# A change to a kernel

A Trainium2 kernel in raw Bass. Each change is traced through the code before it is run; then its result is given, and at the end why.

## The inputs

The reference program's inputs, by name, type and shape:

~~~text
x: float32 [3125, 256]
src: int32 [100000]
dst: int32 [100000]
edge_weight: float32 [100000]
L0_gnn_wq: float32 [256, 256]
L0_gnn_bq: float32 [256]
L0_gnn_wk: float32 [256, 256]
L0_gnn_bk: float32 [256]
L0_gnn_wv: float32 [256, 256]
L0_gnn_bv: float32 [256]
L0_gnn_ws: float32 [256, 256]
L0_gnn_bs: float32 [256]
L0_gnn_we: float32 [1, 1]
L0_gnn_be: float32 [1]
L0_gnn_g1: float32 [256]
L0_gnn_b1: float32 [256]
L0_gnn_g2: float32 [256]
L0_gnn_b2: float32 [256]
L0_gnn_w_ff1: float32 [256, 512]
L0_gnn_b_ff1: float32 [512]
L0_gnn_w_ff2: float32 [512, 256]
L0_gnn_b_ff2: float32 [256]
L0_ffn_router_w: float32 [32, 256]
L0_ffn_router_b: float32 [32]
L0_ffn_W1: float32 [32, 256, 64]
L0_ffn_b1: float32 [32, 64]
L0_ffn_W2: float32 [32, 64, 256]
L0_ffn_b2: float32 [32, 256]
~~~

## The kernel

This version passes the check below. Parts that the changes do not touch are left out, as marked.

~~~python
import concourse.bass as bass
from concourse import mybir
from contextlib import ExitStack
F32 = mybir.dt.float32
F32R = mybir.dt.float32r
BF16 = mybir.dt.bfloat16
I32 = mybir.dt.int32
U32 = mybir.dt.uint32
ALU = mybir.AluOpType
ACT = mybir.ActivationFunctionType
AX = mybir.AxisListType.X
N, D, E = 3125, 256, 100000
FF = 2 * D
NEXP, HID = 32, 64
# ... lines 15 to 17 left out
P = 128
TILE = 125
# ... lines 20 to 26 stand in the diff
NC = PP * PC
SPAN = SUB * CHUNK
PS = PC // SUB
NS = PP * PS
WIN = 5
NW = N // WIN
STEPS = -(-E // SPAN) + NW - 1
GROUP = 2
GC = GROUP * SUB
LOADG = 8
BODY = 2 * LOADG
NG = -(-STEPS // (BODY * GROUP)) * BODY
# ... lines 39 to 46 stand in the diff
MAGIC = 12582912.0
# ... lines 48 to 57 stand in the diff
        self.eng, self.sem, self.per, self.base, self.n = eng, sem, per, 0, 0
    def begin(self, t):
        self.base, self.n = t * self.per, 0
    def end(self):
        assert self.n == self.per, (self.n, self.per)
    def __call__(self, ins, mark=None):
        ins.then_inc(self.sem, 1)
        self.n += 1
        self.eng.wait_ge(self.sem, self.base + self.n)
        if mark is not None:
            self.eng.sem_inc(mark, 1)
def gnn_moe(nc, x, src, dst, edge_weight, wq, bq, wk, bk, wv, bv, ws, bs, we, be, g1, b1, g2, b2,
            w_ff1, b_ff1, w_ff2, b_ff2, router_w, router_b, W1, eb1, W2, eb2, out):
    ctx = ExitStack()
    with ctx:
        def sb(name, shape, dt=F32):
            return ctx.enter_context(nc.sbuf_tensor(name, shape, dt))
        def sem(name):
            return ctx.enter_context(nc.semaphore(name))
        def sem2(name):
            return [sem(name + "0"), sem(name + "1")]
        edge_tab = nc.dram_tensor("edge_tab", [NC, TABW], F32)
        term_rows = nc.dram_tensor("term_rows", [3, SLOTS * SUB, CHUNK], BF16)
# ... lines 81 to 93 stand in the diff
        dist_line = sb("dist_line", [1, DIST, LO], BF16)
        dist_rhs = sb("dist_rhs", [DIST, LO], BF16)
        before = sb("before", [P, P])
# ... lines 97 to 109 left out
        for nm, src_ap, n in (("bv", bv, D), ("bs", bs, D), ("g1", g1, D), ("b1", b1, D), ("g2", g2, D),
                              ("b2", b2, D), ("bf2", b_ff2, D), ("rb", router_b, NEXP), ("be", be, 1),
# ... lines 112 to 126 stand in the diff
            at[0] += cols
            assert at[0] <= ARENA, at[0]
            return arena[0:rows_, at[0] - cols:at[0]]
        step_space = at[0]
        w_e, neg_e = view(EROW, PP), view(EROW + 1, PP)
        F_e, B_e, t_e, dstf = (view(EROW, PP) for _ in range(4))
        di, si = view(EROW, PP).bitcast(I32), view(EROW, PP).bitcast(I32)
        srcf, hi_e, sq_e, sqh_e = F_e, neg_e, w_e, B_e
        edges_only = at[0]
        tab_e = view(PC * TABW, PP).rearrange("p (k c) -> p k c", k=PC)
        codes_o, vals_o = tab_e[:, :, 0:CHUNK], tab_e[:, :, CHUNK:2 * CHUNK]
        terms_o = tab_e[:, :, 2 * CHUNK:TABW].bitcast(BF16).rearrange("p k (c e) -> p k c e", c=3)
# ... lines 139 to 147 stand in the diff
        e_diag = diag_flat[0:PP, NS:NS + 4 * PP]
        diag_c, diag_e = s_diag.rearrange("p (b e) -> p b e", b=PS), e_diag.rearrange("p (b e) -> p b e", b=4)
        c_row = view(SLOTS)
        code_tab, nval_tab = (tables[:, i * SLOTS * SUB:(i + 1) * SLOTS * SUB] for i in range(2))
        keep_tab = tables[:, 2 * SLOTS * SUB:2 * SLOTS * SUB + SLOTS]
        h = view(2 * D, TILE).rearrange("p (s d) -> p s d", s=2)
# ... lines 154 to 171 stand in the diff
        def two(*shape):
            n = 2
# ... lines 174 to 180 left out
        x1c, xf = two(D), two(D)
        x_all = view(NT * D, TILE).rearrange("p (t d) -> p t d", d=D)
# ... lines 183 to 189 stand in the diff
        ES = 8
        xs, ws_e = (V_buf[:, a:a + ES * n].rearrange("p (s c) -> p s c", s=ES) for a, n in ((0, D), (ES * D, W_ROW + 1)))
        xsT, hid, ys = (view(ES * n).rearrange("p (s c) -> p s c", s=ES) for n in (KH * P, P, D))
# ... lines 193 to 199 left out
        cidx = sb("cidx", [P, SUB, SBLK], U32)
        wneg = sb("wneg", [P, SBLK])
        wcnt = sb("wcnt", [P, NW // TILE])
        wrow = sb("wrow", [P, NW // TILE], U32)
        arow0 = sb("arow0", [P, NT], U32)
        arowf = sb("arowf", [P, NT])
# ... lines 206 to 213 stand in the diff
            small_at[0] += cols
            return wk_sb[0:TILE, 0, small_at[0] - cols:small_at[0]]
        st2, st3 = (small(2 * 6).rearrange("p (s c) -> p s c", s=2) for _ in range(2))
        mv2, mv3 = (small(2 * 2).rearrange("p (s c) -> p s c", s=2) for _ in range(2))
        minus_half = sb("minus_half", [TILE, 1])
# ... lines 219 to 225 stand in the diff
        bank = [ctx.enter_context(nc.psum_tensor(f"bank{i}", [P, 512], F32)) for i in range(8)]
        XLOADS = 5
        (pads_set, dst_in, edges_in, scal_in, kv_params_in, params_in, pool_ord, consts_set, dist_in, ws_set,
         ones_set) = (sem(n) for n in (
            "pads_set", "dst_in", "edges_in", "scal_in", "kv_params_in", "params_in", "pool_ord", "consts_set",
            "dist_in", "ws_set", "ones_set"))
        dve_mark, pool_mark = sem("dve_mark"), sem("pool_mark")
        dve_ord, diag_set, rows_bc, dist_set = sem("dve_ord"), sem("diag_set"), sem("rows_bc"), sem("dist_set")
        guard_set, val_set, tab_stored = sem("guard_set"), sem("val_set"), sem("tab_stored")
# ... lines 235 to 241 stand in the diff
        excluded, xb_set = sem("excluded"), sem("xb_set")
        h_ready, hT_ps, hT_ready, kq_ps, vs_ps, k_ready, q_ready, vs_ready = (sem(n) for n in (
# ... lines 244 to 246 left out
        dist_done, x_ready, y_ready, prod_done, sum_ord, sums_ready = (sem(n) for n in (
            "dist_done", "x_ready", "y_ready", "prod_done", "sum_ord", "sums_ready"))
        stored = [sem(f"stored{q}") for q in range(STAGES)]
        q_in, a_in = sem2("q_in"), sem2("a_in")
        k_hi_set, k_split, q_hi_set, q_split = (sem(n) for n in ("k_hi_set", "k_split", "q_hi_set", "q_split"))
        (gidx_set, s_ready, s_used, nmax_set, e_ready, p_ready, front_ord, tr_ready, pt_ready, attn_done, o_used, back_ord,
         x1_ready) = (sem(n) for n in (
            "gidx_set", "s_ready", "s_used", "nmax_set", "e_ready", "p_ready", "front_ord", "tr_ready", "pt_ready",
            "attn_done", "o_used", "back_ord", "x1_ready"))
        (x1s_set, x1n_set, x1b_set, x2s_set, x2_set) = (sem(n) for n in ("x1s_set", "x1n_set", "x1b_set", "x2s_set", "x2_set"))
        st2_set, mv2_set, rs2_set, st3_set, mv3_set, rs3_set = (sem(n) for n in (
            "st2_set", "mv2_set", "rs2_set", "st3_set", "mv3_set", "rs3_set"))
        (x1c_set, x1T_ps, x1T_set, f1_ps, g_set, f2_ps, y2_used, xf_set, xfc_set, xfT_ps, xfT_set, lg_ps,
         lg_set) = (sem(n) for n in (
            "x1c_set", "x1T_ps", "x1T_set", "f1_ps", "g_set", "f2_ps", "y2_used", "xf_set", "xfc_set", "xfT_ps", "xfT_set",
            "lg_ps", "lg_set"))
        (zeros_set, xs_zeroed, w_made, hot_set, ranks_ps, own_set, pos_set, xs_stored, ones_row, oidx_set, xsT_ps, xsT_set,
         hid_ps, hid_set, o_ps, ys_set, o_set, out_done) = (sem(n) for n in (
            "zeros_set", "xs_zeroed", "w_made", "hot_set", "ranks_ps", "own_set", "pos_set", "xs_stored", "ones_row", "oidx_set",
            "xsT_ps", "xsT_set", "hid_ps", "hid_set", "o_ps", "ys_set", "o_set", "out_done"))
        xs_in, w_in, ys_stored = ([sem(f"{n}{q}") for q in range(ES)] for n in ("xs_in", "w_in", "ys_stored"))
# ... lines 268 to 274 stand in the diff
        edge_tab_v = edge_tab.ap().rearrange("(p k) c -> p k c", k=PC)
        def node_tile(v, t):
            return v[:, bass.ds(t, 1), :].rearrange("p t d -> p (t d)")
# ... lines 278 to 330 left out
        def turns(eng, step):
            def turn(i):
                for j in range(BODY):
                    step(i * BODY + j, j, i)
            turn(0)
            with eng.Fori(1, TURNS - 1) as i:
                turn(i)
            turn(TURNS - 1)
        def wait_from(eng, s, value):
            if not (isinstance(value, int) and value <= 0):
                eng.wait_ge(s, value)
        def product_bank(j):
            return bank[j % 2 + 4 * (j % STAGES // 2)]
# ... lines 344 to 366 left out
        def _(sp):
# ... lines 368 to 373 left out
            for ap, dram, s in ((di, dst, dst_in), (w_e, edge_weight, edges_in), (si, src, edges_in)):
                v = dram[0:whole * EROW].rearrange("(p j) -> p j", j=EROW)
                sp.dma_start(ap[0:cut, 0:EROW], v[0:cut, :]).then_inc(s, 16)
                sp.dma_start(ap[cut:whole, 0:EROW], v[cut:whole, :]).then_inc(s, 16)
                sp.dma_start(ap[whole:whole + 1, 0:E - whole * EROW], dram[whole * EROW:E].unsqueeze(0)).then_inc(s, 16)
            sp.wait_ge(dist_set, 1)
            sp.dma_start(dist_dram.ap().rearrange("c l -> (c l)").unsqueeze(0),
                         dist_line[:, :, :].rearrange("o c l -> o (c l)")).then_inc(dist_in, 16)
# ... lines 382 to 388 left out
            for b in range(WIN):
                sp.dma_start(arow0[b:TILE:WIN, :], spread, allow_slow_non_contiguous=True).then_inc(last_in, 16)
            sp.wait_ge(code_set, 1)
# ... lines 392 to 398 stand in the diff
                                 ).then_inc(terms_stored, 16)
            def load_rows(n, s):
                sp.dma_start(dist_rows[2:DIST, s, :], term_rows.ap().rearrange("c i e -> c (i e)")[
                    :, bass.ds(n * LOADW, LOADW)]).then_inc(rows_in[s], 16)
            sp.wait_ge(terms_stored, 16 * SUB * SBLK)
            load_rows(0, 0)
            load_rows(1, 1)
            def load_q(t, s, u):
                wait_from(sp, q_split, t - 1)
                sp.dma_start(qT[:, s, :, :].rearrange("p k t -> p (k t)"),
                             q_v[:, bass.ds(t, 1), :].rearrange("p t c -> p (t c)")).then_inc(q_in[s], 16)
# ... lines 410 to 414 left out
            def put(g, j, i):
                if j % LOADG == 0:
                    sp.dma_start(xs_dram.ap()[bass.ds((2 * i + j // LOADG) * ZROWS, ZROWS), :],
                                 zeros[0:ZROWS, 0:D]).then_inc(xs_zeroed, 16)
                if j % LOADG == LOADG - 2 and not (isinstance(i, int) and i == TURNS - 1):
                    sp.wait_ge(dist_done, g + 2)
# ... lines 421 to 427 stand in the diff
                for dst_ap, src_ap in w_parts[3 * (t - 2):3 * (t - 1)]:
                    sp.dma_start(dst_ap, src_ap, allow_slow_non_contiguous=True).then_inc(w_made, 16)
# ... lines 430 to 438 left out
            def load_xs(j, s, u):
                wait_from(sp, xsT_ps, j - ES + 1)
                sp.dma_start(xs[:, s, :], node_tile(xs_v, j)).then_inc(xs_in[s], 16)
            def put_ys(j, s, u):
                sp.wait_ge(ys_set, j + 1)
                sp.dma_start(node_tile(ys_v, j), ys[:, s, :]).then_inc(ys_stored[s], 16)
# ... lines 445 to 449 left out
            sp.wait_ge(out_done, 16 * XLOADS)
        @block.gpsimd
        def _(pool):
            nc.gpsimd.memset(ident[:, :], 0.0).then_inc(pool_ord, 1)
# ... lines 454 to 456 left out
            nc.gpsimd.affine_select(out=ident[:, :], in_=ident[:, :], compare_op=ALU.not_equal, fill=1.0, base=0,
                                    pattern=[[-1, P]], channel_multiplier=1).then_inc(consts_set, 1)
# ... lines 459 to 471 stand in the diff
            for k in range(KH):
                d = ws_sb[:, k, k * P:(k + 1) * P]
                nc.gpsimd.tensor_tensor(d, d, ident[:, :], ALU.add).then_inc(ws_set, 1)
            nc.gpsimd.affine_select(out=before[:, :], in_=before[:, :], compare_op=ALU.is_gt, fill=0.0, base=0,
                                    pattern=[[1, P]], channel_multiplier=-1).then_inc(ws_set, 1)
            pool.wait_ge(idx_set, 1)
            pool.wait_ge(tab_stored, 16)
            for b in range(SBLK):
# ... lines 480 to 491 stand in the diff
                pool.wait_ge(stored[q], 16 * (last_group // STAGES + 1))
            def fetch(t, s, u):
                if isinstance(t, int) and t == 2:
                    for q in range(STAGES):
                        pool.wait_ge(stored[q], 16 * (NG // STAGES))
                wait_from(pool, p_ready, t - 1)
                nc.gpsimd.tensor_copy(gidx[0:TILE, s:s + 1], arow[0:TILE, bass.ds(t, 1)]).then_inc(gidx_set, 1)
                pool.wait_ge(gidx_set, t + 1)
                pool.sem_inc(pool_mark, 1)
                nc.gpsimd.indirect_dma_start(
                    A_sb[0:TILE, s, :], None, adj.ap()[0:early_rows if isinstance(t, int) and t < 2 else SLOTS * WIN, :],
                    bass.IndirectOffsetOnAxis(ap=gidx[0:TILE, s:s + 1], axis=0)).then_inc(a_in[s], 16)
            each(pool, fetch)
            def ffn_offset(t, s, u):
                pool.wait_ge(x1c_set, t + 1)
                pool.sem_inc(pool_mark, 1)
# ... lines 508 to 545 left out
            for i in range(XLOADS):
                for t in range(i * NT // XLOADS, (i + 1) * NT // XLOADS):
                    nc.gpsimd.indirect_dma_start(xf_all[:, t, :], None, ys_dram.ap()[:, :],
                                                 bass.IndirectOffsetOnAxis(ap=pos_i[:, t:t + 1], axis=0)).then_inc(gath_in[i], 16)
        @block.scalar
        def _(act):
# ... lines 552 to 558 left out
            act.wait_ge(consts_set, NCONST)
            nc.scalar.mul(bqs_col[:, :], bq_col[:, :], SCALE).then_inc(q_ready, 1)
            act.wait_ge(stats_set, 1)
            def n_norm(t, s, u):
                wait_from(act, hT_ps, t - 1)
                nc.scalar.activation(h[:, s, :], node_tile(V, t), ACT.Identity, bias=nmr[:, bass.ds(t, 1)],
                                     scale=rstd[:, bass.ds(t, 1)]).then_inc(h_ready, 1)
            def n_front(t, s, u):
                act.wait_ge(hT_ps, t + 1)
                wait_from(act, vs_ps, t - 1)
                nc.scalar.copy(hT[:, s, :, :], bank[2 + s][:, 0:KH * TILE].rearrange("p (k t) -> p k t", k=KH)).then_inc(hT_ready, 1)
# ... lines 570 to 576 stand in the diff
                    act.wait_ge(q_ready, 1)
# ... lines 578 to 584 left out
                nc.scalar.copy(node_tile(x1, t), bank[6 + s][0:TILE, D:2 * D]).then_inc(vs_ready, 1)
# ... lines 586 to 599 left out
            for t in range(NT - 3, NT):
# ... lines 601 to 607 stand in the diff
                nc.scalar.mul(steps(nval_tab), ps[:, 1, :, :], -1.0).then_inc(tab_set, 1)
            def query_parts(t, s, u):
                act.wait_ge(q_in[s], 16 * (u + 1))
                wait_from(act, s_ready, len(SCH) * (t - 1))
                nc.scalar.copy(q_hi[:, s, :, :], qT[:, s, :, :]).then_inc(q_hi_set, 1)
            for t in range(2):
                query_parts(t, t, 0)
            act.wait_ge(terms_stored, 16 * SUB * SBLK)
            def columns(g, j, i):
                s, q = j % 2, j % STAGES
                act.wait_ge(dist_done, g + 1)
                wait_from(act, prod_done, g - STAGES + 1)
                for k in range(GC):
                    i = g * GC + k
                    ins = nc.scalar.activation(Ys[:, q, k, :], bank[2 + s][:, k * LO:(k + 1) * LO], ACT.Relu,
                                               scale=nval_tab[:, bass.ds(i, 1)])
                ins.then_inc(y_ready, 1)
            turns(act, columns)
            def exps(t, s, b):
                c, n = SCH[b]
                ins = nc.scalar.activation(Z[0:TILE, s, c:c + n], Z[0:TILE, s, c:c + n], ACT.Exp, bias=nmax[:, s:s + 1])
                if b == len(SCH) - 1:
# ... lines 630 to 637 stand in the diff
                wait_from(act, attn_done, t - 1)
# ... lines 639 to 650 left out
            act.wait_ge(sums_ready, NG)
# ... lines 652 to 700 left out
        def _(dve):
# ... lines 702 to 707 left out
            def rounded(ap, in_ap, mul, add):
                od(V_.tensor_scalar(ap, in_ap, mul, add, ALU.mult, ALU.add))
                od(V_.tensor_scalar_add(ap, ap, MAGIC))
                od(V_.tensor_scalar_add(ap, ap, -MAGIC))
# ... lines 712 to 730 left out
            for part in ((0,), range(1, XLOADS)):
                for i in part:
                    dve.wait_ge(nodes_in[i], 16)
                    for t in range(i * NT // XLOADS, (i + 1) * NT // XLOADS):
                        V_.bn_stats(st_tile(st0, t), node_tile(V, t)).then_inc(dve_ord, 1)
# ... lines 736 to 738 left out
                statistics(st0, t0, t1)
# ... lines 740 to 749 stand in the diff
            od(V_.tensor_copy(fcol[0:PP, :], di[:, 0:EROW:SPAN]))
            rounded(fcol[0:PP, :], fcol[0:PP, :], 1.0 / WIN, 0.5 / WIN - 0.5)
# ... lines 752 to 763 left out
            od(V_.tensor_tensor_scan(B_e[:, ::-1], neg_e[:, 1:EROW + 1][:, ::-1], F_e[:, ::-1], -BIG, ALU.add, ALU.max))
            firsts, lasts = dstf[:, 0:1], dstf[:, EROW - 1:EROW]
            for q, col in enumerate((firsts, lasts, B_e[:, 0:1], B_e[:, EROW - 1:EROW])):
# ... lines 767 to 773 stand in the diff
            segcmp, segval = cmp_o[0:PP, 0:2 * PP], cmp_o[0:PP, 2 * PP:4 * PP]
            for q, col in enumerate((firsts, lasts)):
                od(V_.tensor_scalar(segcmp, bank[1][0:PP, 0:2 * PP], col, -1.0, ALU.is_equal, ALU.add))
# ... lines 777 to 782 left out
            V_.scalar_tensor_tensor(t_e, w_e, SHIFT, B_e, ALU.add, ALU.subtract).then_inc(guard_set, 1)
            dve.wait_ge(guard_set, 1)
            for b in range(SBLK):
                od(V_.tensor_scalar(cmp_s, o_row, step_col[:, b:b + 1], None, ALU.is_le))
                od(V_.tensor_reduce(cnt[:, b:b + 1], cmp_s, AX, ALU.add))
            od(V_.tensor_scalar_add(cnt[:, :], cnt[:, :], -1.0))
            for u in range(SUB):
# ... lines 790 to 801 stand in the diff
            od(V_.tensor_scalar_mul(terms_o[:, :, 1, :], chunked(sqh_e), float(P)))
            V_.scalar_tensor_tensor(terms_o[:, :, 2, :], chunked(sqh_e), -float(P), chunked(sq_e), ALU.mult,
# ... lines 804 to 808 left out
            for b in range(NWB):
                od(V_.tensor_scalar(cmp_s[0:TILE, :], s_row[0:TILE, :], win_col[0:TILE, b:b + 1], None, ALU.is_le))
                od(V_.tensor_reduce(wcnt[0:TILE, b:b + 1], cmp_s[0:TILE, :], AX, ALU.add))
            od(V_.tensor_tensor(wcnt[0:TILE, :], wcnt[0:TILE, :], win_col[0:TILE, :], ALU.add))
# ... lines 813 to 819 stand in the diff
            od(V_.scalar_tensor_tensor(pmod[:, :], pmod[:, :], -float(WIN), step_col[:, 0:1], ALU.mult, ALU.add))
            dve.wait_ge(last_in, 16 * WIN)
# ... lines 822 to 824 left out
            dve.wait_ge(rows_bc, 3)
# ... lines 826 to 829 left out
            V_.tensor_tensor(keep_tab[:, 1:SLOTS], c_row[:, 1:SLOTS], c_row[:, 0:SLOTS - 1],
                             ALU.subtract).then_inc(keep_set, 1)
            dve.wait_ge(keep_set, 1)
            dve.wait_ge(tab_set, SBLK)
            dve.wait_ge(terms_stored, 16 * SUB * SBLK)
            def query_rest(t, s, u):
                dve.wait_ge(q_hi_set, t + 1)
# ... lines 837 to 852 stand in the diff
                wait_from(dve, stored[q], 16 * ((BODY // STAGES) * i + j // STAGES))
                for k in range(GROUP):
                    first = isinstance(g, int) and g == 0 and k == 0
                    if k:
# ... lines 857 to 885 stand in the diff
                for b, (c, n) in enumerate(SCH):
                    dve.wait_ge(s_ready, len(SCH) * t + b + 1)
                    dve.sem_inc(dve_mark, 1)
                    V_.tensor_tensor_reduce(out=Z[0:TILE, s, c:c + n], in0=bank[b % 4][0:TILE, 0:n], in1=Z[0:TILE, s, c:c + n],
                                            scale=1.0, scalar=-BIG, op0=ALU.add, op1=ALU.max,
                                            accum_out=mx[:, b:b + 1]).then_inc(s_used, 1)
                dve.wait_ge(s_used, len(SCH) * (t + 1))
                f_ord(V_.tensor_reduce(mxr[:, :], mx[:, 0:len(SCH)], AX, ALU.max))
                V_.tensor_scalar(nmax[:, s:s + 1], mxr[:, :], -1.0, SHIFT, ALU.mult, ALU.add).then_inc(nmax_set, 1)
# ... lines 895 to 901 stand in the diff
                dve.wait_ge(p_ready, t + 1)
# ... lines 903 to 906 left out
                V_.scalar_tensor_tensor(yt[:, :], bank[6 + s][0:TILE, 0:D], rden[:, s:s + 1], node_tile(x1, t),
                                        ALU.mult, ALU.add).then_inc(o_used, 1)
# ... lines 909 to 912 left out
                dve.sem_inc(x1_ready, 1)
# ... lines 914 to 991 left out
            for q, (t0, n) in enumerate(((0, half), (half, NT - half))):
                ps = bank[2 + q][:, 0:n * NEXP].rearrange("p (t e) -> p e t", e=NEXP)
# ... lines 994 to 1001 left out
            for q, (t0, n) in enumerate(((0, half), (half, NT - half))):
                ps = bank[q][0:TILE, 0:n * NEXP].rearrange("p (t e) -> p t e", e=NEXP)
# ... lines 1004 to 1012 left out
            V_.tensor_scalar(own_row[:, :], own[:, :], float(P), step_col[:, 0:1], ALU.mult, ALU.add).then_inc(own_set, 1)
# ... lines 1014 to 1016 left out
                V_.tensor_scalar_max(ys[:, s, :], bank[j_bank(4, s)][:, 0:D], 0.0).then_inc(ys_set, 1)
# ... lines 1018 to 1024 stand in the diff
            mm = nc.tensor.matmul
            tr = nc.tensor.transpose
            pe.wait_ge(consts_set, NCONST)
# ... lines 1028 to 1037 left out
            def n_back(t, s, u):
# ... lines 1039 to 1049 left out
                for k in range(KH):
                    ins = mm(bank[6 + s][0:TILE, D:2 * D], hT[:, s, k, :], ws_sb[:, k, :], start=(k == 0), stop=(k == KH - 1))
# ... lines 1052 to 1059 stand in the diff
            pe.wait_ge(q_ready, NT + 1)
            pe.wait_ge(vs_ready, NT)
# ... lines 1062 to 1065 left out
            ins.then_inc(rows_bc, 1)
            for b in range(SBLK):
                pe.wait_ge(rel_set, b + 1)
                if b >= 2:
                    pe.wait_ge(tab_set, b - 1)
# ... lines 1071 to 1078 left out
            pe.wait_ge(tab_set, SBLK)
            def distances(g, s, j, loads):
                if j % LOADG == 0:
                    pe.wait_ge(rows_in[j // LOADG], 16 * loads)
# ... lines 1083 to 1089 left out
            def product(g, j, i):
                s = j % 2
                pe.wait_ge(y_ready, g + 1)
                if not (isinstance(i, int) and i == TURNS - 1 and j >= BODY - 2):
# ... lines 1094 to 1100 stand in the diff
            pe.wait_ge(sums_ready, NG)
            pe.wait_ge(k_ready, NT)
            def front(t, s, u):
                pe.wait_ge(q_split, t + 1)
                for b, (c, n) in enumerate(SCH):
                    ahead = len(SCH) - 4
# ... lines 1107 to 1116 stand in the diff
                wait_from(pe, o_used, t - 1)
                pe.wait_ge(p_ready, t + 1)
                def weigh(g):
                    j0, n = TRG[g]
# ... lines 1121 to 1123 left out
                    return ins
                for g, (j0, n) in enumerate(TRG):
# ... lines 1126 to 1132 stand in the diff
                weigh(len(TRG) - 1).then_inc(attn_done, 1)
            skewed(pe, front, back)
            pe.wait_ge(s_used, len(SCH) * NT)
# ... lines 1136 to 1215 left out
~~~

## The check

Each version is built for the chip and then run in the instruction-level simulator with its race detector on. The run must end, and the outputs must be finite and agree with the reference within bounds. A version can fail by a data race, a semaphore race, a deadlock, NaN or inf, wrong values, a read of memory that it has not written, or a refusal by the build. The simulator fills memory that was never written with NaN and refuses most reads of bytes that still belong to an earlier tile.

## Change 1, to the kernel above

~~~diff
--- before.py
+++ after.py
@@ -20,7 +20,7 @@
 NT = N // TILE
 KH = D // P
 CHUNK = 128
-SUB = 2
+SUB = 1
 PC = 8
 PP = 98
 EROW = PC * CHUNK
@@ -39,8 +39,11 @@
 TURNS = NG // BODY
 SLOTS = NG * GROUP
 SBLK = SLOTS // P
-LO = 128
-ROW = NT * LO
+HI, LO = 24, 131
+ROW = HI * LO
+MW = WIN * HI
+KB = 448
+NCOL = 7 * KB
 DIST = 5
 TABW = 2 * CHUNK + 3 * CHUNK // 2
 BIG = 1e30
@@ -48,10 +51,10 @@
 SHIFT = 30.0
 SCALE = float(D) ** -0.5
 MT = (N + NEXP * (P - 1)) // P
-ZROWS = MT * P // (2 * TURNS)
+ZROWS = -(-MT * P // (2 * TURNS * 12)) * 12
 XROW = HID + 1
 W_ROW = KH * HID + D + 1
-SCH = [(c, min(512, ROW - c)) for c in range(0, ROW, 512)]
+SCH = [(c, KB) for c in range(0, NCOL, KB)]
 TRG = [(g, min(4, NT - g)) for g in range(0, NT, 4)]
 class Order:
     def __init__(self, eng, sem, per=None):
@@ -81,13 +84,13 @@
         dist_dram = nc.dram_tensor("dist_dram", [DIST, LO], BF16)
         last_lin = nc.dram_tensor("last_lin", [NW], U32)
         adj = nc.dram_tensor("adj", [SLOTS * WIN, ROW], F32)
-        xs_dram = nc.dram_tensor("xs_dram", [MT * P, D], F32)
+        xs_dram = nc.dram_tensor("xs_dram", [2 * TURNS * ZROWS, D], F32)
         ys_dram = nc.dram_tensor("ys_dram", [MT * P, D], F32)
         w_dram = nc.dram_tensor("w_dram", [NEXP * P, W_ROW], F32)
         q_dram = nc.dram_tensor("q_dram", [NT, P, KH * TILE], F32)
         ident = sb("ident", [P, P])
         ones = sb("ones", [P, P])
-        iota_row = sb("iota_row", [P, P])
+        iota_row = sb("iota_row", [P, LO])
         step_col = sb("step_col", [P, SBLK])
         win_col = sb("win_col", [P, NW // TILE])
         pmod = sb("pmod", [P, 1])
@@ -112,15 +115,15 @@
                               ("we", we.rearrange("a b -> (a b)"), 1)):
             rows[nm] = (sb(nm + "_row", [P, n]), src_ap)
         row = {k: v[0] for k, v in rows.items()}
-        with nc.sbuf_tensor("kT", [P, KH, NT, LO], F32) as kT, nc.sbuf_tensor("tables", [P, KH * ROW], F32) as tables:
+        with nc.sbuf_tensor("kT", [P, KH, NCOL], F32) as kT, nc.sbuf_tensor("tables", [P, KH * NCOL], F32) as tables:
             pass
-        k_lo = sb("k_lo", [P, KH, NT, LO], F32R)
-        k_hi = sb("k_hi", [P, KH, NT, LO], F32R)
+        k_lo = sb("k_lo", [P, KH, NCOL], F32R)
+        k_hi = sb("k_hi", [P, KH, NCOL], F32R)
         q_hi, q_lo = sb("q_hi", [P, 2, KH, TILE], F32R), sb("q_lo", [P, 2, KH, TILE], F32R)
         V_buf = sb("V", [P, NT * D])
         V = V_buf[0:TILE, :].rearrange("p (t d) -> p t d", d=D)
         x1 = sb("x1", [TILE, NT, D])
-        ARENA = 19050
+        ARENA = 19260
         arena = sb("arena", [P, ARENA])
         at = [0]
         def view(cols, rows_=P):
@@ -139,9 +142,9 @@
         edges_end = at[0]
         gath = arena[:, 0:SBLK * SUB * TABW].rearrange("p (b u c) -> p b u c", b=SBLK, u=SUB)
         assert SBLK * SUB * TABW <= edges_only
-        cmp_o = view(4 * P)
-        s_row, o_row, iota_c = view(4 * P), view(4 * P), view(4 * P)
-        cmp_s, s_row, o_row, iota_c = (v[:, 0:NS] for v in (cmp_o, s_row, o_row, iota_c))
+        cmp_o = view(NS)
+        s_row, o_row, iota_c = view(NS), view(NS), view(NS)
+        cmp_s = cmp_o
         diag_flat = view(SBLK * P)
         diag = diag_flat.rearrange("p (b e) -> p b e", b=SBLK)
         s_diag = diag_flat[0:PP, 0:NS]
@@ -154,18 +157,20 @@
         hT, qs = (view(2 * KH * TILE).rearrange("p (s k t) -> p s k t", s=2, k=KH) for _ in range(2))
         at[0] = step_space
         STAGES = 4
-        Xs = view(STAGES * GC * TILE).rearrange("p (s k m) -> p s k m", s=STAGES, k=GC)
+        Xs = view(STAGES * GC * MW).rearrange("p (s k m) -> p s k m", s=STAGES, k=GC)
         Ys = view(STAGES * GC * LO).rearrange("p (s k l) -> p s k l", s=STAGES, k=GC)
         stage = view(STAGES * GROUP * LO).rearrange("p (s k l) -> p s k l", s=STAGES, k=GROUP)
         assert at[0] <= SBLK * SUB * TABW
         at[0] = SBLK * SUB * TABW
+        HELD = LOADG * GC
         LOADW = LOADG * GC * CHUNK
         dist_rows = view(LOADW)[0:DIST, :].bitcast(BF16).rearrange("p (s c) -> p s c", s=2)
         assert at[0] <= edges_end
+        held = view(2 * HELD).rearrange("p (h c) -> p h c", h=2)
         step_end = at[0]
         at[0] = 0
         PT = view(2 * NT * TILE).rearrange("p (s j d) -> p s j d", s=2, j=NT)
-        Z = view(2 * ROW).rearrange("p (s c) -> p s c", s=2)
+        Z = view(2 * NCOL).rearrange("p (s c) -> p s c", s=2)
         A_sb = view(2 * ROW).rearrange("p (s c) -> p s c", s=2)
         assert at[0] - 2 * ROW >= step_end
         at[0] = 0
@@ -183,7 +188,7 @@
         xf_all = x_all
         owner = view(MT * NEXP).rearrange("p (j e) -> p j e", e=NEXP)
         RT = NT * NEXP
-        k_flat = kT[:, :, :, :].rearrange("p k j l -> p (k j l)")
+        k_flat = kT[:, :, :].rearrange("p k c -> p (k c)")
         lg, work, hot, total, upto, fresh = (k_flat[:, i * RT:(i + 1) * RT] for i in range(6))
         by_tile = lambda ap: ap.rearrange("p (t e) -> p t e", e=NEXP)
         by_exp = lambda ap: ap.rearrange("p (e t) -> p e t", t=NT)
@@ -206,8 +211,8 @@
         arow = sb("arow", [P, NT], U32)
         gidx = sb("gidx", [P, 2], U32)
         qT = wq_sb[:, :, :].rearrange("p k n -> p (k n)")[:, 0:2 * KH * TILE].rearrange("p (s k t) -> p s k t", s=2, k=KH)
-        st0 = tables[0:TILE, KH * ROW - 6 * NT:KH * ROW].rearrange("p (t c) -> p t c", c=6)
-        assert 2 * SLOTS * SUB + SLOTS + 7 * NT <= KH * ROW
+        st0 = tables[0:TILE, KH * NCOL - 6 * NT:KH * NCOL].rearrange("p (t c) -> p t c", c=6)
+        assert 2 * SLOTS * SUB + SLOTS + 7 * NT <= KH * NCOL
         st1 = wv_sb[0:TILE, 0, 0:6 * NT].rearrange("p (t c) -> p t c", c=6)
         small_at = [0]
         def small(cols):
@@ -219,7 +224,7 @@
         rs2, rs3 = small(2), small(2)
         mean, rstd = sb("mean", [TILE, NT]), sb("rstd", [TILE, NT])
         var, dif = sb("var", [TILE, NT]), sb("dif", [TILE, NT])
-        nmr = tables[0:TILE, KH * ROW - 7 * NT:KH * ROW - 6 * NT]
+        nmr = tables[0:TILE, KH * NCOL - 7 * NT:KH * NCOL - 6 * NT]
         mx, mxr, nmax, den, rden = (small(n) for n in (8, 1, 2, 2, 2))
         has = small(2)
         yt = ws_sb[0:TILE, 0, :]
@@ -235,7 +240,9 @@
         terms_stored = sem("terms_stored")
         code_set, idx_set, rel_set, tabT_done, tab_set, keep_set = (sem(n) for n in (
             "code_set", "idx_set", "rel_set", "tabT_done", "tab_set", "keep_set"))
-        gath_in = [sem(f"gath_in{b}") for b in range(SBLK)]
+        s_copied, codes_held = sem("s_copied"), sem("codes_held")
+        gath_in = [sem(f"gath_in{b}") for b in range(-(-SBLK // 2))]
+        gathered = [16 * min(2, SBLK - 2 * b) for b in range(-(-SBLK // 2))]
         last_set, last_stored, last_in, arow_set = (sem(n) for n in ("last_set", "last_stored", "last_in", "arow_set"))
         stats_set = sem("stats_set")
         nodes_in = [sem(f"nodes_in{i}") for i in range(XLOADS)]
@@ -268,7 +275,7 @@
         NWB = NW // TILE
         NCONST = 8
         x_t = x.rearrange("(t p) d -> p t d", p=TILE)
-        xs_v, ys_v = (v.ap().rearrange("(j p) d -> p j d", p=P) for v in (xs_dram, ys_dram))
+        xs_v, ys_v = (v.ap()[0:MT * P, :].rearrange("(j p) d -> p j d", p=P) for v in (xs_dram, ys_dram))
         out_t = out.rearrange("(t p) d -> p t d", p=TILE)
         adj_v = adj.ap().rearrange("(s d) (h l) -> (d h) s l", d=WIN, l=LO)
         q_v = q_dram.ap().rearrange("t p c -> p t c")
@@ -392,7 +399,7 @@
             sp.wait_ge(val_set, 1)
             sp.dma_start(edge_tab_v, tab_e[:, :, :]).then_inc(tab_stored, 16)
             for b in range(SBLK):
-                sp.wait_ge(gath_in[b], 16 * SUB)
+                sp.wait_ge(gath_in[b // 2], gathered[b // 2])
                 for u in range(SUB):
                     sp.dma_start(term_rows.ap().rearrange("c (i u) e -> i c u e", u=SUB)[b * P:(b + 1) * P, :, u, :],
                                  gath[:, b, u, 2 * CHUNK:TABW].bitcast(BF16).rearrange("p (c e) -> p c e", c=3)
@@ -421,7 +428,7 @@
                     load_rows(2 * i + j // LOADG + 2, j // LOADG)
                 sp.wait_ge(sums_ready, g + 1)
                 sp.dma_start(adj_v[:, bass.ds(g * GROUP, GROUP), :],
-                             stage[0:TILE, j % STAGES, :, :]).then_inc(stored[j % STAGES], 16)
+                             stage[0:MW, j % STAGES, :, :]).then_inc(stored[j % STAGES], 16)
             turns(sp, put)
             for t in range(2, 4):
                 load_q(t, t % 2, t // 2)
@@ -459,13 +466,13 @@
             nc.gpsimd.memset(ones[:, :], 1.0).then_inc(consts_set, 1)
             nc.gpsimd.iota(iota_c[:, :], [[1, PS], [PS, PP]], base=0, channel_multiplier=0,
                            allow_small_or_imprecise_dtypes=True).then_inc(consts_set, 1)
-            nc.gpsimd.iota(iota_row[:, :], [[1, P]], base=0, channel_multiplier=0,
+            nc.gpsimd.iota(iota_row[:, :], [[1, LO]], base=0, channel_multiplier=0,
                            allow_small_or_imprecise_dtypes=True).then_inc(consts_set, 1)
             nc.gpsimd.iota(step_col[:, :], [[P, SBLK]], base=0, channel_multiplier=1,
                            allow_small_or_imprecise_dtypes=True).then_inc(consts_set, 1)
             nc.gpsimd.iota(win_col[:, :], [[TILE, NWB]], base=0, channel_multiplier=1,
                            allow_small_or_imprecise_dtypes=True).then_inc(consts_set, 1)
-            nc.gpsimd.memset(kT[:, :, :, TILE:LO], 0.0).then_inc(consts_set, 1)
+            nc.gpsimd.memset(kT[:, :, N:NCOL], 0.0).then_inc(consts_set, 1)
             nc.gpsimd.memset(minus_half[:, :], -0.5).then_inc(consts_set, 1)
             pool.wait_ge(kv_params_in, 16 * len(first_params))
             pool.wait_ge(consts_set, NCONST)
@@ -480,12 +487,32 @@
                 for u in range(SUB):
                     nc.gpsimd.indirect_dma_start(
                         gath[:, b, u, :], None, edge_tab.ap()[:, :],
-                        bass.IndirectOffsetOnAxis(ap=cidx[:, u, b:b + 1], axis=0)).then_inc(gath_in[b], 16)
+                        bass.IndirectOffsetOnAxis(ap=cidx[:, u, b:b + 1], axis=0)).then_inc(gath_in[b // 2], 16)
             nc.gpsimd.memset(dist_rows[0:2, :, :], 1.0).then_inc(ones_set, 1)
             pool.wait_ge(arow_set, 1)
             pool.wait_ge(keep_set, 1)
             pool.wait_ge(q_stored[0], 16 * (NT // 2 + 1))
             pool.wait_ge(q_stored[1], 16 * (NT // 2))
+            pool.wait_ge(tab_set, SBLK)
+            pool.wait_ge(terms_stored, 16 * SUB * SBLK)
+            def hold_codes(n, h):
+                nc.gpsimd.tensor_copy(held[:, h, :], code_tab[:, bass.ds(n * HELD, HELD)]).then_inc(codes_held, 1)
+            hold_codes(0, 0)
+            def one_hots(g, j, i):
+                h = j // LOADG
+                if j % LOADG == 0:
+                    pool.wait_ge(codes_held, 2 * i + h + 1)
+                if j % LOADG == 2 and not (isinstance(i, int) and i == TURNS - 1 and h):
+                    wait_from(pool, x_ready, g - 2)
+                    hold_codes(2 * i + h + 1, 1 - h)
+                wait_from(pool, prod_done, g - STAGES + 1)
+                pool.sem_inc(pool_mark, 1)
+                for k in range(GC):
+                    c = j % LOADG * GC + k
+                    ins = nc.gpsimd.tensor_scalar(Xs[:, j % STAGES, k, :], iota_row[:, 0:MW], held[:, h, c:c + 1], None,
+                                                  ALU.is_equal)
+                ins.then_inc(x_ready, 1)
+            turns(pool, one_hots)
             last_group = (2 * TILE // WIN + NS - 2) // GROUP
             early_rows = (last_group + 1) * GROUP * WIN
             for q in range(STAGES):
@@ -570,7 +597,7 @@
             def n_back(t, s, u):
                 act.wait_ge(kq_ps, t + 1)
                 for m in range(KH):
-                    ins = nc.scalar.activation(kT[:, m, bass.ds(t, 1), 0:TILE].rearrange("p a l -> p (a l)"),
+                    ins = nc.scalar.activation(kT[:, m, bass.ds(t * TILE, TILE)],
                                                bank[4 + s][:, m * TILE:(m + 1) * TILE], ACT.Identity, bias=bk_col[:, m:m + 1])
                 ins.then_inc(k_ready, 1)
                 if isinstance(t, int):
@@ -601,7 +628,7 @@
                 step(t, t % 2, t // 2, (t + 1) // 2)
             for b in range(SBLK):
                 act.wait_ge(tabT_done, b + 1)
-                ps = bank[6 + b % 2][:, :].rearrange("p (c u i) -> p c i u", c=2, u=SUB)
+                ps = bank[6 + b % 2][:, 0:2 * SUB * P].rearrange("p (c u i) -> p c i u", c=2, u=SUB)
                 def steps(tab):
                     return tab[:, b * SUB * P:(b + 1) * SUB * P].rearrange("p (i u) -> p i u", u=SUB)
                 nc.scalar.copy(steps(code_tab), ps[:, 0, :, :])
@@ -630,8 +657,7 @@
                     ins.then_inc(e_ready, 1)
             def key_parts(b):
                 c, n = SCH[b]
-                j = slice(c // LO, (c + n) // LO)
-                nc.scalar.copy(k_hi[:, :, j, :], kT[:, :, j, :]).then_inc(k_hi_set, 1)
+                nc.scalar.copy(k_hi[:, :, c:c + n], kT[:, :, c:c + n]).then_inc(k_hi_set, 1)
             def weights(t, s, t_next, u):
                 if not (isinstance(t, int) and t + 2 >= NT):
                     query_parts(t + 2, s, u + 1)
@@ -740,10 +766,11 @@
                 V_.scalar_tensor_tensor(nmr[:, t0:t1], mean[:, t0:t1], -1.0, rstd[:, t0:t1], ALU.mult, ALU.mult).then_inc(stats_set, 1)
             dve.wait_ge(consts_set, NCONST)
             i1 = iota_row[0:1, :]
-            od(V_.tensor_tensor(cmp_o[0:1, 0:P], i1, i1, ALU.mult))
-            rounded(cmp_o[0:1, P:2 * P], cmp_o[0:1, 0:P], 1.0 / P, 0.0)
-            od(V_.tensor_scalar_mul(dist_line[:, 0, :], cmp_o[0:1, P:2 * P], float(P)))
-            od(V_.scalar_tensor_tensor(dist_line[:, 1, :], cmp_o[0:1, 0:P], -1.0, dist_line[:, 0, :], ALU.add, ALU.subtract))
+            lo_sq, lo_sqh = cmp_o[0:1, 0:LO], cmp_o[0:1, LO:2 * LO]
+            od(V_.tensor_tensor(lo_sq, i1, i1, ALU.mult))
+            rounded(lo_sqh, lo_sq, 1.0 / P, 0.0)
+            od(V_.tensor_scalar_mul(dist_line[:, 0, :], lo_sqh, float(P)))
+            od(V_.scalar_tensor_tensor(dist_line[:, 1, :], lo_sq, -1.0, dist_line[:, 0, :], ALU.add, ALU.subtract))
             od(V_.tensor_copy(dist_line[:, 2, :], i1))
             V_.memset(dist_line[:, 3:DIST, :], 1.0).then_inc(dist_set, 1)
             dve.wait_ge(dst_in, 16 * 3)
@@ -767,7 +794,9 @@
                 ins = V_.tensor_scalar(diag_e[:, q, :], ident[0:PP, 0:PP], col, None, ALU.mult)
             ins.then_inc(diag_set, 1)
             dve.wait_ge(rows_bc, 1)
-            od(V_.tensor_copy(s_row, bank[0][:, 0:NS]))
+            od(V_.tensor_copy(s_row[:, 0:512], bank[0][:, 0:512]))
+            od(V_.tensor_copy(s_row[:, 512:NS], bank[1][:, 0:NS - 512]))
+            dve.sem_inc(s_copied, 1)
             od(V_.memset(s_row[:, 0:1], 0.0))
             od(V_.tensor_tensor(o_row, s_row, iota_c, ALU.add))
             dve.wait_ge(rows_bc, 2)
@@ -790,12 +819,12 @@
                 ins = V_.tensor_scalar(cidx[:, u, :], cnt[:, :], float(SUB), float(u), ALU.mult, ALU.add)
             ins.then_inc(idx_set, 1)
             od(V_.tensor_tensor(wneg[:, :], cnt[:, :], step_col[:, :], ALU.subtract))
-            od(V_.tensor_scalar_mul(wneg[:, :], wneg[:, :], float(WIN * NT)))
+            od(V_.tensor_scalar_mul(wneg[:, :], wneg[:, :], float(WIN * HI)))
             chunked = lambda ap: ap.rearrange("p (k e) -> p k e", k=PC)
             od(V_.tensor_copy(srcf, si))
-            rounded(hi_e[:, 0:EROW], srcf, 1.0 / TILE, 0.5 / TILE - 0.5)
-            od(V_.scalar_tensor_tensor(codes_o, chunked(dstf), float(NT), chunked(hi_e[:, 0:EROW]), ALU.mult, ALU.add))
-            od(V_.scalar_tensor_tensor(srcf, hi_e[:, 0:EROW], -float(TILE), srcf, ALU.mult, ALU.add))
+            rounded(hi_e[:, 0:EROW], srcf, 1.0 / LO, 0.5 / LO - 0.5)
+            od(V_.scalar_tensor_tensor(codes_o, chunked(dstf), float(HI), chunked(hi_e[:, 0:EROW]), ALU.mult, ALU.add))
+            od(V_.scalar_tensor_tensor(srcf, hi_e[:, 0:EROW], -float(LO), srcf, ALU.mult, ALU.add))
             od(V_.tensor_scalar_mul(terms_o[:, :, 0, :], chunked(srcf), -2.0))
             od(V_.tensor_tensor(sq_e, srcf, srcf, ALU.mult))
             rounded(sqh_e, sq_e, 1.0 / P, 0.0)
@@ -813,7 +842,7 @@
             od(V_.tensor_scalar(wcnt[0:TILE, :], wcnt[0:TILE, :], -1.0, float(WIN), ALU.add, ALU.mult))
             V_.tensor_copy(wrow[0:TILE, :], wcnt[0:TILE, :]).then_inc(last_set, 1)
             for b in range(SBLK):
-                dve.wait_ge(gath_in[b], 16 * SUB)
+                dve.wait_ge(gath_in[b // 2], gathered[b // 2])
                 codes = gath[:, b, :, 0:CHUNK]
                 V_.tensor_scalar_add(codes, codes, wneg[:, b:b + 1]).then_inc(rel_set, 1)
             rounded(pmod[:, :], step_col[:, 0:1], 1.0 / WIN, 0.5 / WIN - 0.5)
@@ -837,16 +866,6 @@
                 V_.tensor_tensor(q_lo[:, s, :, :], qT[:, s, :, :], q_hi[:, s, :, :].bitcast(F32), ALU.subtract).then_inc(q_split, 1)
             for t in range(2):
                 query_rest(t, t, 0)
-            def one_hot(g, s, k):
-                cols = slice(k * SUB, (k + 1) * SUB)
-                ins = V_.tensor_tensor(Xs[:, s, cols, :], iota_row[:, 0:TILE].unsqueeze(1).to_broadcast([P, SUB, TILE]),
-                                       code_tab[:, bass.ds(g * GC + k * SUB, SUB)].unsqueeze(2).to_broadcast([P, SUB, TILE]),
-                                       ALU.is_equal)
-                if k == GROUP - 1:
-                    ins.then_inc(x_ready, 1)
-            for g in range(STAGES - 1):
-                for k in range(GROUP):
-                    one_hot(g, g, k)
             def sums(g, j, i):
                 q = j % STAGES
                 dve.wait_ge(prod_done, g + 1)
@@ -857,29 +876,27 @@
                         dve.wait_ge(sum_ord, g * (GROUP - 1) + k)
                     elif not first:
                         dve.wait_ge(sums_ready, g)
-                    prev = stage[0:TILE, q, k - 1, :] if k else stage[0:TILE, (q - 1) % STAGES, GROUP - 1, :]
-                    ps = product_bank(j)[0:TILE, k * LO:(k + 1) * LO]
+                    prev = stage[0:MW, q, k - 1, :] if k else stage[0:MW, (q - 1) % STAGES, GROUP - 1, :]
+                    ps = product_bank(j)[0:MW, k * LO:(k + 1) * LO]
                     if first:
-                        ins = V_.tensor_copy(stage[0:TILE, q, k, :], ps)
+                        ins = V_.tensor_copy(stage[0:MW, q, k, :], ps)
                     else:
-                        ins = V_.scalar_tensor_tensor(stage[0:TILE, q, k, :], prev,
-                                                      keep_tab[0:TILE, bass.ds(g * GROUP + k, 1)], ps, ALU.mult, ALU.add)
+                        ins = V_.scalar_tensor_tensor(stage[0:MW, q, k, :], prev,
+                                                      keep_tab[0:MW, bass.ds(g * GROUP + k, 1)], ps, ALU.mult, ALU.add)
                     ins.then_inc(sum_ord if k < GROUP - 1 else sums_ready, 1)
-                    if not (isinstance(i, int) and i == TURNS - 1 and j > BODY - STAGES):
-                        one_hot(g + STAGES - 1, (q - 1) % STAGES, k)
             turns(dve, sums)
             f_ord = Order(dve, front_ord, 1)
             b_ord = Order(dve, back_ord, 6)
             dve.wait_ge(params_in, 16 * len(params))
             def key_rest(b):
                 c, n = SCH[b]
-                j = slice(c // LO, (c + n) // LO)
                 dve.wait_ge(k_hi_set, b + 1)
-                V_.tensor_tensor(k_lo[:, :, j, :], kT[:, :, j, :], k_hi[:, :, j, :].bitcast(F32), ALU.subtract).then_inc(k_split, 1)
+                V_.tensor_tensor(k_lo[:, :, c:c + n], kT[:, :, c:c + n], k_hi[:, :, c:c + n].bitcast(F32),
+                                 ALU.subtract).then_inc(k_split, 1)
             def exclude(t, s, u):
                 dve.wait_ge(a_in[s], 16 * (u + 1))
                 wait_from(dve, tr_ready, len(TRG) * (t - 1))
-                V_.tensor_scalar(Z[0:TILE, s, :], A_sb[0:TILE, s, :], 0.0, -BIG, ALU.is_equal, ALU.mult).then_inc(excluded, 1)
+                V_.tensor_scalar(Z[0:TILE, s, :], A_sb[0:TILE, s, 0:NCOL], 0.0, -BIG, ALU.is_equal, ALU.mult).then_inc(excluded, 1)
             def guard(t, s, u):
                 f_ord.begin(t)
                 dve.wait_ge(excluded, t + 1)
@@ -895,7 +912,7 @@
                 f_ord.end()
             def weigh(t, s, u):
                 dve.wait_ge(e_ready, t + 1)
-                V_.tensor_tensor_reduce(out=Z[0:TILE, s, :], in0=Z[0:TILE, s, :], in1=A_sb[0:TILE, s, :], scale=1.0,
+                V_.tensor_tensor_reduce(out=Z[0:TILE, s, :], in0=Z[0:TILE, s, :], in1=A_sb[0:TILE, s, 0:NCOL], scale=1.0,
                                         scalar=0.0, op0=ALU.mult, op1=ALU.add, accum_out=den[:, s:s + 1]).then_inc(p_ready, 1)
             def back(t, s, u):
                 b_ord.begin(t)
@@ -1018,7 +1035,7 @@
             pipeline(dve, (e_out, 0), n=MT, per=ES)
             for i in range(XLOADS):
                 c = slice(i * NT // XLOADS, (i + 1) * NT // XLOADS)
-                dve.wait_ge(gath_in[i], 16 * (SUB + NT // XLOADS))
+                dve.wait_ge(gath_in[i], gathered[i] + 16 * (NT // XLOADS))
                 V_.tensor_tensor(x1[:, c, :], x1[:, c, :], xf_all[:, c, :], ALU.add).then_inc(o_set, 1)
         @block.tensor
         def _(pe):
@@ -1052,8 +1069,10 @@
                 ins.then_inc(vs_ps, 1)
             def spread():
                 pe.wait_ge(diag_set, 1)
-                mm(bank[0][:, 0:NS], ones[0:PP, :], s_diag, start=True, stop=True).then_inc(rows_bc, 1)
+                mm(bank[0][:, 0:512], ones[0:PP, :], s_diag[:, 0:512], start=True, stop=True)
+                mm(bank[1][:, 0:NS - 512], ones[0:PP, :], s_diag[:, 512:NS], start=True, stop=True).then_inc(rows_bc, 1)
                 pe.wait_ge(diag_set, 2)
+                pe.wait_ge(s_copied, 1)
                 mm(bank[1][:, 0:4 * PP], ones[0:PP, :], e_diag, start=True, stop=True).then_inc(rows_bc, 1)
             skewed(pe, n_front, n_back, pause=spread)
             pe.wait_ge(hT_ready, NT)
@@ -1094,7 +1113,7 @@
                     distances(g + 2, s, (j + 2) % BODY, i + 1 + (j + 2) // BODY)
                 pe.wait_ge(x_ready, g + 1)
                 for k in range(GC):
-                    o = product_bank(j)[0:TILE, k // SUB * LO:(k // SUB + 1) * LO]
+                    o = product_bank(j)[0:MW, k // SUB * LO:(k // SUB + 1) * LO]
                     ins = mm(o, Xs[:, j % STAGES, k, :], Ys[:, j % STAGES, k, :], start=(k % SUB == 0), stop=(k % SUB == SUB - 1))
                 ins.then_inc(prod_done, 1)
             turns(pe, product)
@@ -1107,10 +1126,9 @@
                     wait_from(pe, s_used, len(SCH) * t + (b - 3 if b >= 4 else min(b + 1 - ahead, 0)))
                     if isinstance(t, int) and t == 0:
                         pe.wait_ge(k_split, b + 1)
-                    j = slice(c // LO, (c + n) // LO)
                     parts = [(q, v, k) for k in range(KH) for q, v in ((q_hi, k_hi), (q_hi, k_lo), (q_lo, k_hi))]
                     for i, (q, v, k) in enumerate(parts):
-                        ins = mm(bank[b % 4][0:TILE, 0:n], q[:, s, k, :], v[:, k, j, :].rearrange("p j l -> p (j l)"),
+                        ins = mm(bank[b % 4][0:TILE, 0:n], q[:, s, k, :], v[:, k, c:c + n],
                                  start=(i == 0), stop=(i == len(parts) - 1))
                     ins.then_inc(s_ready, 1)
             def back(t, s, u):
@@ -1126,7 +1144,7 @@
                     wait_from(pe, pt_ready, len(TRG) * t + (g - 1 if g >= 2 else 0))
                     for j in range(n):
                         ins = tr(bank[4 + g % 2][0:TILE, j * TILE:(j + 1) * TILE],
-                                 Z[0:TILE, s, (j0 + j) * LO:(j0 + j) * LO + TILE], ident[0:TILE, 0:TILE])
+                                 Z[0:TILE, s, (j0 + j) * TILE:(j0 + j + 1) * TILE], ident[0:TILE, 0:TILE])
                     ins.then_inc(tr_ready, 1)
                     if g:
                         weigh(g - 1)
~~~

### Trace

1. Hunks in order.
- Constants: SUB 1; HI=24, LO=131, ROW=3144, MW=120, KB=448, NCOL=3136; ZROWS rounded up; seven SCH blocks of 448.
- `xs_dram` height and `iota_row` width.
- `kT`, `tables`, `k_lo`, `k_hi` flat in NCOL; ARENA 19260.
- NS-wide rows; `Xs` 120 wide; new `held`; `Z` NCOL wide.
- `k_flat`, `st0`, `nmr` offsets.
- Semaphores `s_copied`, `codes_held`; `gath_in` paired.
- Stores from 120 partitions; Pool memset of columns N:NCOL.
- One-hots move from DVE to Pool.
- ACT and DVE key slices, the `lo_sq` lines, two-bank `s_row` copy, codes in base HI.
- PE spread over banks 0 and 1, product shape, scores, transposes.

2. Counts. SPAN=128, NC=NS=784, STEPS=782+624=1406, NG=44·16=704, TURNS=44, SLOTS=1408, SBLK=11, GC=2. MT=56, so 7168 rows are needed; ZROWS=7·12=84 and 88·84=7392. The last zero store starts at 87·84=7308 and ends at 7392, the new height.

3. Does the arena fit? Edges: 1024+1025+4·1024+2·1024=8193, plus `tab_e` 3584, gives `edges_end`=11777. Four NS rows add 3136 (14913), `diag_flat` 1408 (16321), `c_row` 1408 (17729), `h` 512, `hT` and `qs` 1000: 19241, within 19260. `e_diag` ends at 784+392=1176, inside 1408. `gath` is 11·448=4928; `Xs`+`Ys`+`stage` is 960+1048+1048=3056, below it from step_space 0. `dist_rows` is 4928..6976, `held` 6976..7008. `PT`+`Z` end at 12522, above step_end, and `A_sb` ends at 18810. `tables` needs 2816+1408+175=4399 of 6272. The arena grows 840 bytes, while the two KH·NCOL tensors shrink 512 each, so SBUF use does not grow materially.

4. Are the bytes under `dist_rows` and `held` dead? They lie in `t_e`, `dstf` and `di`. The old `gath` spanned 0..7168 and was filled after the same `pool.wait_ge(tab_stored, 16)`. The first new write there, the `dist_rows` memset, comes after that wait too; `held` is written later still, after `keep_set`. `Xs` overlays `gath`, whose readers are DVE, the transposes and the term stores. Pool now waits `tab_set` SBLK and `terms_stored` 16·11 before any one-hot, which covers them all.

5. Pool loop. `hold_codes(0, 0)` gives codes_held 1; g=0 waits for 1. At g=2 the x_ready value is 0, so the wait is skipped, and half 1 of `held` has no reader yet; count 2. g=8 waits for 2. At g=10 the wait is x_ready 8: groups 0..7, the last readers of half 0, are done before it is overwritten. Middle, i=20: j=0 waits 41; j=2 waits x_ready 320 and copies codes 41·16.. into half 1; j=8 waits 42. Last turn: j=2 copies n=87, ending at 1408; j=8 waits 88; the final copy is skipped. Total 88, matching.

6. `Xs` reuse: g=4 waits prod_done 1, so group 0's product has finished with slot 0; g=703 waits 700, that is groups 0..699. PE waits `x_ready` g+1, carried by the second Pool instruction. The Trainium skill's GPSIMD page warns that Pool instructions are no barrier between cores, but each core takes its own share in order and completion needs all eight. The one-hot reads only its own partition's scalar, so no core depends on another. Operands are SBUF fp32 with a [P,1] scalar. DVE's removed block carried no wait of its own.

7. Could Pool's read of `code_tab` meet ACT's `k_hi` write over `tables`? ACT waits sums_ready 704, which follows prod_done, x_ready and hence every `codes_held` wait. Ordered.

8. Does the longer Pool program block anyone? `fetch` moves behind all 704 groups. The sums loop needs PE, ACT, DVE and SP only, none waiting on `a_in` until later. The early `stored` waits use last_group=(50+782)//2=416, rows below 4170; later groups write above. No cycle.

9. Values. hi=src//131 is at most 23; the rounding margin is 0.0038, far above fp32 error. Relative code is d·24+h, below 120. `adj_v` has strides 3144=24·131 and 131, so (d h) merges, giving partition d·24+h and column src. lo reaches 130: the square 16900 splits into 132·128 and a remainder within ±64; 260 and 132·128 fit bf16 exactly. Columns 3125..3143 have no source, so they come out zero and are excluded. Keys there are memset.

10. Product: k=0 at columns 0..131, k=1 at 131..262 of one bank, each start and stop. The PSUM page says the second start clears bits, not data, and nothing accumulates onto k=0 afterwards.

11. Spread: PE writes bank 0 (512) and bank 1 (272), increments rows_bc once in order. DVE copies both through `od`, then increments `s_copied`; PE waits for that before `e_diag` rewrites bank 1. Both diag_set increments precede DVE's rows_bc wait, so no cycle.

12. `gath_in`: six semaphores with totals 32 five times and 16; each wait takes the whole total. The final waits add 16·5 to 32, for indices 0..4. Two new semaphores replace the two dropped.

13. Is the third broadcast safe? `c_row` is now 1408 columns, three banks instead of two, raised under one rows_bc. DVE has already given every `rel_set`, so PE's transposes in banks 6/7, and distances in 2/3, need not wait for the `c_row` copy by any printed line. Banks 0, 1, 4 and 5 are guarded by x_ready through `keep_set`. The lines choosing the banks are left out, as are those of `distances`, so this stays open as the main risk.

14. Scores: 7·448=3136; transposes reach 25·125=3125; `A_sb` is read to 3136 of 3144. `k_flat` uses 4800 of 6272.

15. No printed line gives a fault. The riskiest new access is Pool's rewrite of `held` and `Xs`, closed by `wait_from(pool, x_ready, g - 2)` and `wait_from(pool, prod_done, g - STAGES + 1)`. A pass is expected; an unordered access in the three-bank `c_row` broadcast is the likeliest alternative.

Verdict before the run: it passes the check (chance of passing: 64 in 100).

### Result

The version failed with a data race.

~~~text
PsumBankConflict: PSUM bank conflict (core 0): PE WRITE(bank0) and the earlier DVE READ(bank0) both use PSUM bank 0, partitions 0-31, and nothing orders them: the earlier instruction is DVE instruction #211 and engine PE is only synchronized with DVE instructions through #207.
Prior Instruction I-3675 : DVE TensorScalarPtr wait:S[sum_ord]>=1 out=[dt.float32@arena_set+2139:[[19260, 120], [1, 131]]] in=[dt.float32@arena_set+2008:[[19260, 120], [1, 131]], dt.float32@tables_set+2817:[[6272, 120], [1, 1]], dt.float32@bank0_set+131:[[512, 120], [1, 131]]] op0=AluOpType.mult reverse0=False op1=AluOpType.add reverse1=False apply_transpose=False is_tensor_scalar_addr=False is_scalar_tensor_tensor=True is_tensor_tensor_scan=False negate_second_output=False  update:S[sums_ready]++1
Current Instruction I-5905 :  PE Matmult wait:S[x_ready]>=5 out=[dt.float32@bank0_set:[[512, 120], [1, 131]]] in=[dt.float32@arena_set+960:[[19260, 128], [1, 131]], dt.float32@arena_set:[[19260, 128], [1, 120]]] start_tensor_calc=True stop_tensor_calc=True tile_size=(128, 128) tile_position=(0, 0) 
~~~

## Trying a fix

The prior instruction waits `sum_ord` 1 and reads bank 0 at +131: `sums` of group 0, k=1 (output 2008+131, keep column 2816+1). The current one waits `x_ready` 5: the k=0 matmul of group 4, to which `product_bank` gives bank 0 again. Before the change DVE issued the one-hot of group g+3 after its sums of group g, so `x_ready` g+1 on PE also covered the sums of group g-4. The move to Pool's `one_hots` removed that: Pool waits `prod_done` g-3, which says only that PE itself has written. A repair must order PE's write of group g after `sums_ready` g-3. It belongs in `product`, where the bank is overwritten; `Xs` needs only `prod_done`. All four product banks share this slip and this line.

~~~diff
--- before.py
+++ after.py
@@ -1113,4 +1113,5 @@
                     distances(g + 2, s, (j + 2) % BODY, i + 1 + (j + 2) // BODY)
                 pe.wait_ge(x_ready, g + 1)
+                wait_from(pe, sums_ready, g - STAGES + 1)
                 for k in range(GC):
                     o = product_bank(j)[0:MW, k // SUB * LO:(k // SUB + 1) * LO]
~~~

Group 4 now waits for `sums_ready` 1, raised by the very read in the message; group 703 waits for 700. The k=0 read precedes it through `sum_ord`. No cycle appears: sums of g-4 need only the products up to g-4 and stores up to g-8. Groups 0 to 3 skip the wait. No space total or increment changes. The remaining risk is a later fault that this early stop hid, in the attention part or in left-out lines. Chance of passing: 82 in 100.

The patched version passed the check.

The run confirms that one wait on `sums_ready` in `product` orders each return to a product bank, and that no second fault was hidden from this check; the patched version was not run on a chip. The patch cures the fault and keeps the one-hots on Pool. It gives up only the start of group g's product before DVE has read group g-4, an overlap that reuse of the bank forbids. There is a second place to mend: in `one_hots`, a wait for `sums_ready` g-3 in place of `prod_done` g-3 would cover both `Xs` and the bank, because `sums` waits for `prod_done` first and `x_ready` would carry the order to PE. That form was not run.

## Why change 1 failed

The protection before the change was indirect: DVE's one-hots stood behind its own `dve.wait_ge(sums_ready, g)`, so the signal that `Xs` was ready also told PE that an old product had been read.

The rule comes from the message and the Trainium skill's PSUM page: two engines in one bank and quadrant at the same time collide, with wrong data and an error. The new product could also replace a product not yet read.

On a chip. The failing version is exposed whenever PE gets ahead (not run).

The trace in hindsight. Step 6 found the edit and misjudged it. It checked `Xs` reuse through `prod_done`, then closed with "DVE's removed block carried no wait of its own". That is literally so, but the block's place on DVE's queue made its signal carry the waits in front of it.

Step 10 looked at bank columns and start flags inside one group and never asked who last read the bank. Step 13 said "Banks 0, 1, 4 and 5 are guarded by x_ready through `keep_set`"; that holds for the `c_row` broadcast, and the step did not go on to ask about the return of each bank after four groups.

Step 8's "The sums loop needs PE, ACT, DVE and SP only" leaves out Pool, which now gives `x_ready` in that loop. Its conclusion that there is no cycle still holds.

Evaluating `product_bank` for j=0 to 4 gives 0, 1, 4, 5, 0. Listing PE's printed waits before the fifth product then shows nothing from the first group's `sums`. So step 15's "No printed line gives a fault" was false, and the access it called the riskiest, Pool's rewrite of `held` and `Xs`, was not the one that failed. Its likeliest alternative, the `c_row` broadcast, was a different place too; the patched version leaves it unchanged and passed this check.

To carry over. When work that signals a semaphore moves to another engine, list what the old signal implied through earlier waits on its old queue, and recheck every buffer its consumer reuses, PSUM banks included, not only the buffer the moved work writes.
